# A change to a kernel

A Trainium2 kernel in raw Bass. Each change is traced through the code before it is run; then its result is given, and at the end why.

## The inputs

From the reference program:

~~~python
kernel_name = 'mk_audio_tower_d1_tok_aud1d1024_r4_da87fd'
~~~

The reference program's inputs, by name, type and shape:

~~~text
x: float32 [32, 1024]
L0_tok_W_h: float32 [512, 32]
L0_tok_b_h: float32 [512]
L0_tok_W_o: float32 [256, 512]
L0_tok_b_o: float32 [256]
L0_tok_W_r: float32 [256, 32]
L0_tok_b_r: float32 [256]
L0_attn_Wq: float32 [16, 16]
L0_attn_Wk: float32 [16, 16]
L0_attn_Wv: float32 [16, 16]
L0_attn_W_out: float32 [256, 256]
L0_attn_b_out: float32 [256]
L0_ffn_w_freq_real: float32 [256, 256]
L0_ffn_w_freq_imag: float32 [256, 256]
L0_ffn_bias: float32 [256]
~~~

## The kernel

This version passes the check below. Parts that the changes do not touch are left out, as marked.

~~~python
from contextlib import ExitStack
import concourse.bass as bass
import numpy as np
from concourse import mybir
F32 = mybir.dt.float32
BF16 = mybir.dt.bfloat16
F32R = mybir.dt.float32r
ALU = mybir.AluOpType
ACT = mybir.ActivationFunctionType
AX_X = mybir.AxisListType.X
P = 128
BATCH, LENGTH = 32, 1024
PATCH = 16
TOK = LENGTH // PATCH
# ... lines 15 to 18 left out
NC = HID // P
D = 256
HEADS, HD = 16, 16
T = BATCH * TOK // P
# ... lines 23 to 25 left out
QUADS = 4
AWAKE_FIRST, AWAKE_NEXT = 8, 2
WHOLE_ON = 14
WHOLE_SIDE = 14
EPS = 1e-5
def launch_constants():
    k = np.arange(P)[:, None].astype(np.float64)
    n = np.arange(D)[None, :].astype(np.float64)
    cosine = np.cos(2 * np.pi * k * n / D)
    sine = np.sin(2 * np.pi * k * n / D)
# ... lines 36 to 51 stand in the diff
FOLDED = np.concatenate([np.arange(P), [P], np.arange(D - 1, P, -1)])
def audio_tower_kernel(nc, a, out):
    with ExitStack() as ctx:
        def sb(name, shape, dtype=F32):
            return ctx.enter_context(nc.sbuf_tensor(name, shape, dtype))
        def sem(name):
            return ctx.enter_context(nc.semaphore(name))
# ... lines 59 to 65 stand in the diff
        br = sb("br", [P, HALF])
# ... lines 67 to 90 left out
        cols = sb("cols", [P, 4, P])
# ... lines 92 to 99 left out
        fbias_bc = sb("fbias_bc", [P, D])
# ... lines 101 to 107 left out
        h_all = sb("h_all", [P, T, D])
# ... lines 109 to 111 left out
        rstd1 = sb("rstd1", [P, T])
        shift1 = sb("shift1", [P, T])
# ... lines 114 to 134 stand in the diff
        sideT = sb("sideT", [P, D])
        side_hi = sb("side_hi", [P, D], F32R)
# ... lines 137 to 164 stand in the diff
            sem("x_placed"), sem("x_rest_set"), sem("x_late_placed"), sem("x_late_rest_set"))
# ... lines 166 to 174 left out
        halfway_done, halfway_copied, mixw_done, mix_split = (
            sem("halfway_done"), sem("halfway_copied"), sem("mixw_done"), sem("mix_split"))
# ... lines 177 to 180 left out
        h_copied, hb_done, stats1_done, mv1_done, ve1_done, rstd1_done, shift1_done = (
            sem("h_copied"), sem("hb_done"), sem("stats1_done"), sem("mv1_done"), sem("ve1_done"),
            sem("rstd1_done"), sem("shift1_done"))
# ... lines 184 to 197 stand in the diff
        value_led, mix_led = sem("value_led"), sem("mix_led")
        value_kept = sem("value_kept")
        mix_kept = sem("mix_kept")
        pv_done, on_set = sem("pv_done"), sem("on_set")
        proj_done, h2_done = sem("proj_done"), sem("h2_done")
        stats2_done, mv2_done, ve2_done, rstd2_done = sem("stats2_done"), sem("mv2_done"), sem("ve2_done"), sem("rstd2_done")
        h2b_done, freq_done, y_set = sem("h2b_done"), sem("freq_done"), sem("y_set")
# ... lines 205 to 209 left out
        def first(t, n):
# ... lines 211 to 216 stand in the diff
        W_SLOTS = (slice(1, 6, 2), slice(2, 5, 2), slice(0, 1))
        x_slots = x_terms[:, :, 0:STACK].rearrange("p t (n f) -> p t n f", f=TERM)
        w_slots = w_terms[:, :, 0:STACK].rearrange("p c (n f) -> p c n f", f=TERM)
        block = ctx.enter_context(nc.Block())
        @block.sync
        def _(sp):
            sp.dma_start(xs[:, 0:HEAD, :], x_tok[:, 0:HEAD, :]).then_inc(x_loaded, 16)
            sp.dma_start(bh[:], a["b_h"].rearrange("(p c) -> p c", p=P)).then_inc(bh_loaded, 16)
            sp.dma_start(wo_raw[:], a["W_o"].rearrange("(c p) i -> p c i", p=P)).then_inc(wo_loaded, 16)
            sp.dma_start(wf_raw[:, NC:, :], a["W_r"].rearrange("(p c) f -> p c f", p=P)).then_inc(wr_loaded, 16)
            sp.dma_start(br[:], a["b_r"].rearrange("(p c) -> p c", p=P)).then_inc(br_loaded, 16)
            sp.dma_start(bo[:], a["b_o"].rearrange("(p c) -> p c", p=P)).then_inc(br_loaded, 16)
            for i, name in enumerate(("Wq", "Wk", "Wv")):
                sp.dma_start(wqk[:, i, :], a[name]).then_inc(wqk_loaded, 16)
            sp.dma_start(xs[:, HEAD:, :], x_tok[:, HEAD:, :]).then_inc(x_late_loaded, 16)
# ... lines 232 to 238 stand in the diff
                sp.dma_start(dst[:], a[name].rearrange("(c p) n -> p c n", p=P)).then_inc(freq_loaded, 16)
            sp.dma_start(cosine[:], a["cosine"]).then_inc(freq_loaded, 16)
            sp.dma_start(sine[:], a["sine"]).then_inc(freq_loaded, 16)
            sp.dma_start(fbias_bc[:], a["bias"].partition_broadcast(P)).then_inc(bias_loaded, 16)
# ... lines 243 to 266 stand in the diff
        def _(act):
            act.dma_start(wf_raw[:, 0:NC, :], a["W_h"].rearrange("(p c) f -> p c f", p=P)).then_inc(wh_loaded, 16)
            act.dma_start(ident[:], a["identity"]).then_inc(ident_loaded, 16)
            act.wait_ge(const_set, 1)
            nc.scalar.activation(warm[:], half_neg[:, 0:1], ACT.Silu)
# ... lines 272 to 283 left out
            def silu(t, par):
# ... lines 285 to 288 left out
                if at(t, 1):
                    act.wait_ge(wo_turned, 2)
                    nc.scalar.activation(wo_hi[:, 2:4, :].rearrange("p c n -> p (c n)"), bank[WO_BANK[1]][:],
                                         ACT.Copy).then_inc(wo_copied, 1)
                nc.scalar.activation(bank[HID_BANK[par]][:], bank[HID_BANK[par]][:], ACT.Silu).then_inc(silu_done, 1)
            def copy_h(t, par):
                act.wait_ge(mix_done, t + 1)
                nc.scalar.activation(tile_of(h_all, t), bank[MIX_BANK[par]][:, 0:D], ACT.Copy).then_inc(h_copied, 1)
# ... lines 297 to 299 left out
            silu(2, 0)
# ... lines 301 to 318 stand in the diff
                    nc.scalar.activation(pT[:, j, :], bank[j][:, D:2 * D], ACT.Exp).then_inc(exp_done, 1)
# ... lines 320 to 331 stand in the diff
            def lead_mix_weights():
                act.wait_ge(mixw_done, HALF)
                nc.scalar.activation(mix_hi[:].rearrange("p c n -> p (c n)"), bank[MIXW_BANK][:], ACT.Copy,
                                     scale=1.0 / D).then_inc(mix_led, 1)
# ... lines 336 to 347 stand in the diff
                if i + 1 < T:
# ... lines 349 to 354 stand in the diff
                                     ACT.Copy).then_inc(value_kept, 1)
            for t in range(3, T):
                silu(t, t % 2)
                if t == T // 2 + 1:
                    copy_xT(0)
# ... lines 360 to 363 left out
                if t == T // 2 + 4:
                    copy_xT(1)
                if t == T - 2:
                    copy_q(1)
                if t == T - 1:
# ... lines 369 to 375 stand in the diff
            exponent(0)
# ... lines 377 to 381 left out
        def _(pool):
            nc.gpsimd.memset(half_neg[:], -0.5).then_inc(const_set, 1)
            nc.gpsimd.memset(w_terms[:, :, STACK:P], 0.0).then_inc(const_set, 1)
# ... lines 385 to 421 left out
            nc.gpsimd.tensor_copy(wrep[:].rearrange("p i (r d) -> p i r d", d=HD),
                                  wqk[:].unsqueeze(2).to_broadcast([HD, 3, P // HD, HD])).then_inc(reps_set, 1)
            nc.gpsimd.tensor_copy(erep[:].rearrange("p (r d) -> p r d", d=HD),
                                  ident[0:HD, 0:HD].unsqueeze(1).to_broadcast([HD, P // HD, HD])).then_inc(reps_set, 1)
            pool.wait_ge(x_late_loaded, 16)
            place_late(0, xs[:, HEAD:, :])
            late_remainder(0, xs[:, HEAD:, :])
# ... lines 429 to 437 stand in the diff
            nc.gpsimd.tensor_tensor(rows[:, 2, :], fi[:, 0, :], fi[:, 1, :], ALU.add).then_inc(rows_set, 1)
# ... lines 439 to 445 left out
            for i in range(2):
                nc.gpsimd.tensor_tensor(cols[:, i, 1:P], rows[:, i, 1:P], rows[:, i, P + 1:D], ALU.add)
                nc.gpsimd.tensor_copy(cols[:, i, 0:1], rows[:, i, 0:1]).then_inc(cols_set, 1)
            for i in range(2):
                nc.gpsimd.tensor_tensor(cols[:, 2 + i, 1:P], rows[:, 2 + i, P + 1:D], rows[:, 2 + i, 1:P],
                                        ALU.subtract)
                nc.gpsimd.tensor_copy(cols[:, 2 + i, 0:1], rows[:, i, P:P + 1]).then_inc(cols_set, 1)
            pool.wait_ge(bias_loaded, 32)
            def inv_std1(g):
                tiles = slice(GROUP * g, GROUP * (g + 1))
# ... lines 456 to 493 stand in the diff
                if t >= 1:
                    pool.wait_ge(freq_done, t)
                nc.gpsimd.tensor_tensor(side_lo[:], sideT[:], side_hi[:].bitcast(F32), ALU.subtract).then_inc(side_lo_set, 1)
# ... lines 497 to 500 left out
            def split_on(t):
                pool.wait_ge(on_hi_set, t + 1)
# ... lines 503 to 525 stand in the diff
            for t in range(1, 5):
                residual_bias(t)
# ... lines 528 to 535 stand in the diff
            for t in range(T // 2, EARLY):
                residual_bias(t)
            normalize(3)
# ... lines 539 to 548 left out
        @block.vector
# ... lines 550 to 557 stand in the diff
                                      src[:, 0:NC, :].unsqueeze(2).to_broadcast([P, NC, n, TERM])).then_inc(wh_placed, 1)
# ... lines 559 to 565 left out
            nc.vector.tensor_reduce(wb[:, 0:NC, PATCH], wf_raw[:, 0:NC, PATCH:], AX_X, ALU.add).then_inc(wh_set, 1)
# ... lines 567 to 599 left out
            nc.vector.tensor_copy(wr_termsT[:].rearrange("f (p c) -> f c p", c=HALF),
# ... lines 601 to 607 stand in the diff
                nc.vector.tensor_tensor(wv_blocks[:], bank[4][:, P:2 * P], blocks[:], ALU.mult).then_inc(small_copied, 1)
# ... lines 609 to 654 left out
                                        ALU.subtract).then_inc(value_copied, 1)
# ... lines 656 to 666 stand in the diff
            for t in range(3, T):
# ... lines 668 to 681 left out
                if t == 7:
                    mean_shift(0)
# ... lines 684 to 690 stand in the diff
                if t in (10, 11):
# ... lines 692 to 699 left out
                if t == T - 1:
# ... lines 701 to 709 stand in the diff
            def split_max(t):
                dve.wait_ge(max_done, QUADS * (t + 1))
                if t >= 1:
                    dve.wait_ge(max_turned, t)
                nc.vector.tensor_copy(max_terms[:, :, 0:4], rowmax).then_inc(max_hi_set, 1)
# ... lines 715 to 744 stand in the diff
                    dve.wait_ge(h2b_done, t - 1)
                dve.wait_ge(hb_done, t + 1)
                dve.wait_ge(proj_done, t + 1)
                nc.vector.tensor_tensor(h2[t % 2][:], bank[PROJ_BANK][:, 0:D], hb_all[:, t, :], ALU.add).then_inc(h2_done, 1)
            def variance2(t):
                dve.wait_ge(h2_done, t + 1)
                nc.vector.bn_stats(stats2[:], h2[t % 2][:]).then_inc(stats2_done, 1)
                dve.wait_ge(stats2_done, t + 1)
                if t >= 1:
# ... lines 754 to 761 stand in the diff
                    split_x(i + 3)
                if i + 2 < T:
# ... lines 764 to 774 stand in the diff
            split_x(2)
# ... lines 776 to 779 left out
            for j in range(QUADS):
# ... lines 781 to 788 stand in the diff
                for t in range(t0, t0 + n):
                    last = pe.transpose(bank16[to][:, (t - t0) * P:(t - t0 + 1) * P], x_terms[:, t, :], ident16[:])
                last.then_inc(turned, 1)
            def turn_wo(g):
                for c in (2 * g, 2 * g + 1):
                    for k in range(HALF):
                        at0 = (c % 2) * D + k * P
                        last = pe.transpose(bank[WO_BANK[g]][:, at0:at0 + P], wo_raw[:, k, bass.ds(c, P, step=NC)], ident[:])
# ... lines 797 to 807 left out
            for c in range(NC):
                last = pe.transpose(bank16[0][:, c * P:(c + 1) * P], w_terms[:, c, :], ident16[:])
            last.then_inc(w_turned, 1)
            keep_awake(AWAKE_NEXT)
            def hidden(t, par):
                if not first(t, 2):
                    pe.wait_ge(lo_done, t - 1)
                for c in range(NC):
                    last = pe.matmul(bank[HID_BANK[par]][:, c * P:(c + 1) * P], w_termsT[:, c * P:(c + 1) * P],
# ... lines 817 to 860 left out
            for c in range(HALF):
                last = pe.transpose(bank16[WR_BANK][:, c * P:(c + 1) * P], w_terms[:, NC + c, :], ident16[:])
# ... lines 863 to 866 left out
            def turn_wout():
                pe.wait_ge(wout_loaded, 16)
                for c in range(HALF):
                    for k in range(HALF):
                        last = pe.transpose(bank[2 + c][:, k * P:(k + 1) * P], wout_raw[:, k, c * P:(c + 1) * P], ident[:])
                    last.then_inc(wout_turned, 1)
            def scores_inputs(t):
# ... lines 874 to 879 stand in the diff
                            rows32 = slice(32 * j, 32 * j + 32)
                            last = pe.matmul(bank[j][TOK * b:TOK * b + TOK, half * P:(half + 1) * P],
                                             qT[t % 3][rows32, half, TOK * b:TOK * b + TOK],
                                             xzT[t % 3][rows32, 2 * half + b, :, :].rearrange("p e k -> p (e k)"),
                                             start=True, stop=True)
                            if half == HALF - 1 and b == 1:
                                last.then_inc(scores_done, 1)
            def keyed_scores(t):
                for half in range(HALF):
                    for b in range(2):
                        for j in range(QUADS):
                            rows32 = slice(32 * j, 32 * j + 32)
                            at0 = D + half * P + TOK * b
                            pe.matmul(bank[j][:, at0:at0 + TOK],
                                      xzT[t % 3][rows32, 2 * half + b, :, :].rearrange("p e k -> p (e k)"),
                                      qT[t % 3][rows32, half, TOK * b:TOK * b + TOK],
                                      start=(half == 0 and b == 0), stop=False, skip_group_check=True)
            def take_max(t):
                pe.wait_ge(max_copied, t + 1)
                if t == 0:
                    pe.wait_ge(minus_set, 1)
                for half in range(HALF):
                    for j in range(QUADS):
                        rows32 = slice(32 * j, 32 * j + 32)
                        last = pe.matmul(bank[j][:, D + half * P:D + (half + 1) * P], minus_rows[rows32, half, :],
                                         maxT[rows32, :], start=False, stop=(half == HALF - 1), skip_group_check=True)
                        if half == HALF - 1:
                            last.then_inc(keyed_done, 1)
            def turn_max(t):
# ... lines 909 to 937 stand in the diff
                if t == 0:
                    pe.wait_ge(mix_split, 1)
                if t >= 1:
                    pe.wait_ge(y_set, t)
                if t >= WHOLE_SIDE:
                    for half in range(HALF):
                        last = pe.matmul(bank[FREQ_BANK][:, D:2 * D], sideT[:, half * P:(half + 1) * P], mix_whole[:, half, :],
                                         start=(half == 0), stop=(half == HALF - 1))
                    last.then_inc(freq_done, 1)
                    return
                for half in range(HALF):
                    for w in (mix_hi, mix_lo):
                        pe.matmul(bank[FREQ_BANK][:, D:2 * D], side_hi[:, half * P:(half + 1) * P], w[:, half, :],
                                  start=(half == 0 and w is mix_hi), stop=False)
                pe.wait_ge(side_lo_set, t + 1)
                for half in range(HALF):
                    last = pe.matmul(bank[FREQ_BANK][:, D:2 * D], side_lo[:, half * P:(half + 1) * P], mix_hi[:, half, :],
                                     start=False, stop=(half == HALF - 1))
                last.then_inc(freq_done, 1)
            def project(t):
                if t == 0:
                    pe.wait_ge(mix_kept, 1)
                if t >= WHOLE_ON:
                    pe.wait_ge(on_set, t + 1)
                    for half in range(HALF):
                        last = pe.matmul(bank[PROJ_BANK][:, 0:D], onT[:, half, :], value_whole[:, half, :],
                                         start=(half == 0), stop=(half == HALF - 1))
                    last.then_inc(proj_done, 1)
                    return
                pe.wait_ge(on_hi_set, t + 1)
                for half in range(HALF):
                    for w in (value_hi, value_lo):
                        pe.matmul(bank[PROJ_BANK][:, 0:D], on_hi[:, half, :], w[:, half, :],
                                  start=(half == 0 and w is value_hi), stop=False)
                pe.wait_ge(on_lo_set, t + 1)
                for half in range(HALF):
                    last = pe.matmul(bank[PROJ_BANK][:, 0:D], on_lo[:, half, :], value_hi[:, half, :],
                                     start=False, stop=(half == HALF - 1))
# ... lines 976 to 985 stand in the diff
                pe.wait_ge(x_lo_set, t + 1)
                if t == 0:
                    pe.wait_ge(score_split, 1)
                out_q = bank[QUERY_BANK][:, D:2 * D]
                pe.matmul(out_q, score_hi[:], x_hi[:], start=True, stop=False)
                pe.matmul(out_q, score_lo[:], x_hi[:], start=False, stop=False)
                pe.matmul(out_q, score_hi[:], x_lo[:], start=False, stop=True).then_inc(q_done, 1)
# ... lines 993 to 997 left out
            def rows_spectrum(c):
                pe.wait_ge(cols_set, 4)
                half = bank[HALFWAY_BANK][:, c * D:(c + 1) * D]
                pe.matmul(half, cols[:, 2 * c, :], cosine[:], start=True, stop=False)
                pe.matmul(half, cols[:, 2 * c + 1, :], sine[:], start=False, stop=True).then_inc(halfway_done, 1)
# ... lines 1003 to 1007 left out
# ... lines 1008 to 1030 stand in the diff
                    weigh(i + 1)
            for t in range(2, T):
# ... lines 1033 to 1054 left out
                if t == T - 1:
# ... lines 1056 to 1059 left out
                    scores(0)
# ... lines 1061 to 1064 left out
                if t == 7:
# ... lines 1066 to 1073 stand in the diff
    "L0_attn_W_out": "W_out", "L0_attn_b_out": "b_out", "L0_ffn_w_freq_real": "wr", "L0_ffn_w_freq_imag": "wi",
# ... lines 1075 to 1093 left out
~~~

## The check

Each version is built for the chip and then run in the instruction-level simulator with its race detector on. The run must end, and the outputs must be finite and agree with the reference within bounds. A version can fail by a data race, a semaphore race, a deadlock, NaN or inf, wrong values, a read of memory that it has not written, or a refusal by the build. The simulator fills memory that was never written with NaN and refuses most reads of bytes that still belong to an earlier tile. The race detector takes semaphore waits and drains, with what follows from them, as order. Queue order serves between TensorE's matmuls and transposes, except in the row-tile case below; on another engine it does not order a compute instruction's write after an earlier compute instruction's read, whatever the distance. It also counts as data races, when nothing orders them, two engines on one PSUM bank and 32-partition quadrant, reads included; two matmuls from different row tiles of one tiling mode into one bank and quadrant; and two Pool instructions in which different Q7 cores both read or both write the same 16 partitions, the cores being counted from each operand's start partition. A wait on an engine's compute instruction covers its earlier compute instructions. Most reads of SBUF or PSUM bytes last written under another tensor's name are refused, padding included.

## Change 1, to the kernel above

~~~diff
--- before.py
+++ after.py
@@ -36,16 +36,14 @@
     sine[0] = np.cos(np.pi * n[0])
     r = np.arange(P)
     head_blocks = (r[:, None] // HD == r[None, :] // HD).astype(np.float32)
-    parity = (np.stack([r // HD % 2, r // HD % 2, r // TOK, r // TOK], 1) == [0, 1, 0, 1]).astype(np.float32)
+    parity = (r[:, None] // HD % 2 == np.arange(2)).astype(np.float32)
     head_of = 2 * np.arange(HALF)[:, None] + np.arange(P)[None, :] // TOK
     minus_rows = np.where((r[:, None, None] % 32 < 8) & (r[:, None, None] % 4 == head_of[None]), -1.0, 0.0).astype(np.float32)
-    pair_ones = (r[:, None] // TOK == np.arange(32)[None, :] // HD).astype(np.float32)
     return {
         "identity": np.eye(P, dtype=np.float32),
         "head_blocks": head_blocks,
         "parity": parity,
         "minus_rows": minus_rows,
-        "pair_ones": pair_ones,
         "cosine": cosine.astype(np.float32),
         "sine": sine.astype(np.float32),
     }
@@ -59,7 +57,7 @@
         ident = sb("ident", [P, P])
         ident16 = sb("ident16", [P, P], BF16)
         blocks = sb("blocks", [P, P])
-        parity = sb("parity_sb", [P, 4])
+        parity = sb("parity_sb", [P, 2])
         cosine = sb("cosine_sb", [P, D])
         sine = sb("sine_sb", [P, D])
         bh = sb("bh", [P, NC])
@@ -114,21 +112,20 @@
         half_neg = sb("half_neg", [P, T])
         warm = sb("warm", [P, 1])
         idle_rows = sb("idle_rows", [P, HID], BF16)
-        xh = [sb(f"xh{i}", [P, D]) for i in range(2)]
-        xblk = [sb(f"xblk{i}", [P, 2, D]) for i in range(2)]
+        xh = [sb(f"xh{i}", [P, D]) for i in range(3)]
+        xblk = [sb(f"xblk{i}", [P, 2, 2 * QUADS, 2 * HD]) for i in range(2)]
         x_hi = sb("x_hi", [P, D], F32R)
         x_lo = sb("x_lo", [P, D], F32R)
         xzT = [sb(f"xzT{i}", [P, 2 * HALF, 2, TOK]) for i in range(3)]
         qT = [sb(f"qT{i}", [P, HALF, P]) for i in range(3)]
         minus_raw = sb("minus_raw", [P, HALF, P])
         minus_rows = sb("minus_rows_sb", [P, HALF, P], F32R)
-        pair_ones = sb("pair_ones_sb", [P, 32])
         max_terms = sb("max_terms", [P, QUADS, 32], F32R)
         maxT = sb("maxT", [P, P], F32R)
         pT = sb("pT", [P, QUADS, D])
-        sumsT = sb("sumsT", [P, D])
-        inv_sum = sb("inv_sum", [P, D // 32, 2])
-        inv_rows = sb("inv_rows", [P, D])
+        weighedT = sb("weighedT", [P, 2, D // 32, 32])
+        inv_sum = sb("inv_sum", [P, 2, D // 32])
+        on_rows = sb("on_rows", [P, D // 32, 2, HD])
         onT = sb("onT", [P, HALF, P])
         on_hi = sb("on_hi", [P, HALF, P], F32R)
         on_lo = sb("on_lo", [P, HALF, P], F32R)
@@ -137,28 +134,32 @@
         side_lo = sb("side_lo", [P, D], F32R)
         hb_all = sb("hb_all", [P, T, D])
         h2 = [sb(f"h2_{i}", [P, D]) for i in range(2)]
-        h2b = [sb(f"h2b{i}", [P, D]) for i in range(2)]
+        h2b = [sb(f"h2b{i}", [P, D]) for i in range(3)]
         stats2 = sb("stats2", [P, 6])
         mv2 = sb("mv2", [P, 2])
         ve2 = sb("ve2", [P, 1])
-        rstd2 = [sb(f"rstd2_{i}", [P, 1]) for i in range(2)]
+        rstd2 = [sb(f"rstd2_{i}", [P, 1]) for i in range(3)]
         y = [sb(f"y{i}", [P, D]) for i in range(2)]
-        bank = [ctx.enter_context(nc.psum_tensor(f"bank{i}", [P, 512], F32)) for i in range(8)]
+        score_banks = ctx.enter_context(nc.psum_tensor("score_banks", [P, QUADS, 512], F32))
+        bank = [score_banks[:, j, :] for j in range(QUADS)]
+        bank.append(ctx.enter_context(nc.psum_tensor("bank4", [P, 512], F32)))
+        weighed = ctx.enter_context(nc.psum_tensor("weighed", [P, 2, 512], F32))
+        bank += [weighed[:, 0, :], weighed[:, 1, :], ctx.enter_context(nc.psum_tensor("bank7", [P, 512], F32))]
         bank16 = [b[:].bitcast(BF16) for b in bank]
         HID_BANK, MIX_BANK = (0, 1), (6, 5)
         WO_BANK = (2, 3)
         WR_BANK = 7
         VALUE_BANK, HALFWAY_BANK, MIXW_BANK = 2, 3, 7
-        X_BANK, PV_BANK, MAX_BANK, PROJ_BANK = 4, 5, 6, 7
-        FREQ_BANK, SIDE_BANK, QUERY_BANK = PROJ_BANK, MAX_BANK, X_BANK
-        rowmax = bank[MAX_BANK][:, P:P + 4 * QUADS].rearrange("p (j h) -> p j h", h=4)
+        PV_BANK = (5, 6)
+        QUERY_BANK, SIDE_BANK, MAX_BANK, PROJ_BANK, FREQ_BANK = 4, 4, PV_BANK[1], 7, 7
+        rowmax = score_banks[:, :, 0:4]
         bh_loaded, br_loaded = sem("bh_loaded"), sem("br_loaded")
         x_loaded, x_late_loaded = sem("x_loaded"), sem("x_late_loaded")
         wh_loaded, wr_loaded, wo_loaded = sem("wh_loaded"), sem("wr_loaded"), sem("wo_loaded")
         ident_loaded, att_loaded, wout_loaded, freq_loaded, bias_loaded = (
             sem("ident_loaded"), sem("att_loaded"), sem("wout_loaded"), sem("freq_loaded"), sem("bias_loaded"))
         idle_set = sem("idle_set")
-        const_set, zeros_set, ident16_set = sem("const_set"), sem("zeros_set"), sem("ident16_set")
+        const_set, blocks_set, ident16_set = sem("const_set"), sem("blocks_set"), sem("ident16_set")
         wh_set, wr_set, wh_placed, wr_placed, wh_rest_set, wr_rest_set = (
             sem("wh_set"), sem("wr_set"), sem("wh_placed"), sem("wr_placed"), sem("wh_rest_set"), sem("wr_rest_set"))
         x_placed, x_rest_set, x_late_placed, x_late_rest_set = (
@@ -184,14 +185,13 @@
         xh_set, x1_turned, xT_copied, xzT_copied = sem("xh_set"), sem("x1_turned"), sem("xT_copied"), sem("xzT_copied")
         x_lo_set = sem("x_lo_set")
         score_led, score_split = sem("score_led"), sem("score_split")
-        xblk_same = sem("xblk_same")
-        xblk_crossed = [sem("xblk_crossed0"), sem("xblk_crossed1")]
+        xblk_placed = [sem("xblk_placed0"), sem("xblk_placed1")]
         q_done, q_copied = sem("q_done"), sem("q_copied")
         scores_done, max_done, max_turned, max_copied = (
             sem("scores_done"), sem("max_done"), sem("max_turned"), sem("max_copied"))
         max_hi_set, max_lo_set = sem("max_hi_set"), sem("max_lo_set")
         keyed_done, exp_done = sem("keyed_done"), sem("exp_done")
-        sums_turned, inv_done, inv_spread = sem("sums_turned"), sem("inv_done"), sem("inv_spread")
+        pv_turned, inv_done, on_divided = sem("pv_turned"), sem("inv_done"), sem("on_divided")
         side_turned, side_copied = sem("side_turned"), sem("side_copied")
         side_hi_set, side_lo_set = sem("side_hi_set"), sem("side_lo_set")
         on_hi_set, on_lo_set = sem("on_hi_set"), sem("on_lo_set")
@@ -211,6 +211,8 @@
             return isinstance(t, int) and t < n
         def at(i, n):
             return isinstance(i, int) and i == n
+        def turned_x(t):
+            return bank[4][:, 0:D] if t < 3 else bank[PV_BANK[0]][:, D:2 * D]
         def has(t):
             return not isinstance(t, int) or 0 <= t < T
         X_SLOTS = (slice(0, 3), slice(3, 5), slice(5, 6))
@@ -232,7 +234,6 @@
             sp.dma_start(blocks[:], a["head_blocks"]).then_inc(att_loaded, 16)
             sp.dma_start(parity[:], a["parity"]).then_inc(att_loaded, 16)
             sp.dma_start(minus_raw[:], a["minus_rows"]).then_inc(att_loaded, 16)
-            sp.dma_start(pair_ones[:], a["pair_ones"]).then_inc(att_loaded, 16)
             sp.dma_start(wout_raw[:], a["W_out"].rearrange("(c p) i -> p c i", p=P)).then_inc(wout_loaded, 16)
             sp.dma_start(bout_bc[:], a["b_out"].partition_broadcast(P)).then_inc(bias_loaded, 16)
             for name, dst in (("wr", fr), ("wi", fi)):
@@ -243,24 +244,23 @@
             def store(t):
                 sp.wait_ge(y_set, t + 1)
                 sp.dma_start(out_tok[:, t, :], y[t % 2][:]).then_inc(y_stored[t % 2], 16)
-            def place_crossed(t):
+            def place(t):
                 sp.wait_ge(xh_set, t + 1)
                 if t >= 2:
                     sp.wait_ge(pv_done, t - 1)
+                heads = xh[t % 3][:].rearrange("p (g e d) -> p g e d", e=2, d=HD)
                 for b in range(2):
-                    e = 1 - b
-                    sp.dma_start(
-                        xblk[t % 2][TOK * e:TOK * e + TOK, b, :].rearrange("p (g e d) -> p g e d", e=2, d=HD)[:, :, e, :],
-                        xh[t % 2][TOK * b:TOK * b + TOK, :].rearrange("p (g e d) -> p g e d", e=2, d=HD)[:, :, e, :]
-                    ).then_inc(xblk_crossed[t % 2], 16)
-            sp.wait_ge(zeros_set, 2)
-            place_crossed(0)
-            place_crossed(1)
-            for i in range(T + 1):
+                    for e in range(2):
+                        sp.dma_start(xblk[t % 2][TOK * e:TOK * e + TOK, b, :, 0:HD],
+                                     heads[TOK * b:TOK * b + TOK, :, e, :]).then_inc(xblk_placed[t % 2], 16)
+            sp.wait_ge(blocks_set, 2)
+            place(0)
+            place(1)
+            for i in range(T + 3):
                 if i + 2 < T:
-                    place_crossed(i + 2)
-                if i >= 1:
-                    store(i - 1)
+                    place(i + 2)
+                if i >= 3:
+                    store(i - 3)
             for par in range(2):
                 sp.wait_ge(y_stored[par], 16 * (T // 2))
         @block.scalar
@@ -301,18 +301,20 @@
             copy_h(1, 1)
             def copy_xT(t):
                 act.wait_ge(x1_turned, t + 1)
-                nc.scalar.activation(x_hi[:], bank[X_BANK][:, 0:D], ACT.Copy).then_inc(xT_copied, 1)
+                nc.scalar.activation(x_hi[:], turned_x(t), ACT.Copy).then_inc(xT_copied, 1)
             def copy_xzT(t):
                 for e in range(2):
-                    nc.scalar.activation(xzT[t % 3][:, :, e, :], bank[X_BANK][:, 0:D].rearrange("p (g k) -> p g k", k=TOK),
+                    nc.scalar.activation(xzT[t % 3][:, :, e, :], turned_x(t).rearrange("p (g k) -> p g k", k=TOK),
                                          ACT.Copy, scale=parity[:, e:e + 1]).then_inc(xzT_copied, 1)
             def copy_q(t):
                 act.wait_ge(q_done, t + 1)
+                if t >= 4:
+                    act.wait_ge(side_turned, t - 3)
                 nc.scalar.activation(qT[t % 3][:].rearrange("p a t -> p (a t)"), bank[QUERY_BANK][:, D:2 * D],
                                      ACT.Copy).then_inc(q_copied, 1)
             def copy_max(t):
                 act.wait_ge(max_turned, t + 1)
-                nc.scalar.activation(maxT[:], bank[MAX_BANK][:, 0:P], ACT.Copy).then_inc(max_copied, 1)
+                nc.scalar.activation(maxT[:], bank[MAX_BANK][:, D:D + P], ACT.Copy).then_inc(max_copied, 1)
             def exponent(t):
                 for j in range(QUADS):
                     act.wait_ge(keyed_done, QUADS * t + j + 1)
@@ -320,12 +322,12 @@
             def copy_side(t):
                 act.wait_ge(side_turned, t + 1)
                 if t < WHOLE_SIDE:
-                    nc.scalar.activation(side_hi[:], bank[SIDE_BANK][:, D:2 * D], ACT.Copy).then_inc(side_hi_set, 1)
+                    nc.scalar.activation(side_hi[:], bank[SIDE_BANK][:, 0:D], ACT.Copy).then_inc(side_hi_set, 1)
                 if t >= 1 and t - 1 < WHOLE_SIDE:
                     act.wait_ge(side_lo_set, t)
                 elif t >= 1:
                     act.wait_ge(freq_done, t)
-                nc.scalar.activation(sideT[:], bank[SIDE_BANK][:, D:2 * D], ACT.Copy).then_inc(side_copied, 1)
+                nc.scalar.activation(sideT[:], bank[SIDE_BANK][:, 0:D], ACT.Copy).then_inc(side_copied, 1)
             def lead_on(t):
                 act.wait_ge(on_set, t + 1)
                 nc.scalar.activation(on_hi[:], onT[:], ACT.Copy).then_inc(on_hi_set, 1)
@@ -336,12 +338,11 @@
                 nc.scalar.activation(mix_whole[:].rearrange("p c n -> p (c n)"), bank[MIXW_BANK][:], ACT.Copy,
                                      scale=1.0 / D).then_inc(mix_kept, 1)
             def step(i):
+                if i + 3 < T:
+                    copy_xT(i + 3)
                 if i + 1 < T:
                     copy_max(i + 1)
-                if i >= 1:
-                    copy_side(i - 1)
                 if i + 3 < T:
-                    copy_xT(i + 3)
                     copy_xzT(i + 3)
                 if i < WHOLE_ON:
                     lead_on(i)
@@ -349,6 +350,8 @@
                     exponent(i + 1)
                 if i + 3 < T:
                     copy_q(i + 3)
+                if i >= 1:
+                    copy_side(i - 1)
             def keep_value_weights():
                 act.wait_ge(value_copied, 1)
                 nc.scalar.activation(value_whole[:].rearrange("p c n -> p (c n)"), bank[VALUE_BANK][:],
@@ -369,7 +372,7 @@
                     copy_xT(2)
                 copy_h(t - 1, (t - 1) % 2)
             nc.scalar.activation(warm[:], half_neg[:, 0:1], ACT.Exp)
-            act.wait_ge(att_loaded, 64)
+            act.wait_ge(att_loaded, 48)
             copy_xzT(2)
             copy_h(T - 1, 1)
             copy_max(0)
@@ -429,9 +432,8 @@
             place_late(1, x_late_rest[0][:])
             late_remainder(1, x_late_rest[0][:])
             place_late(2, x_late_rest[1][:])
-            pool.wait_ge(att_loaded, 64)
+            pool.wait_ge(att_loaded, 48)
             nc.gpsimd.tensor_copy(minus_rows[:], minus_raw[:]).then_inc(minus_set, 1)
-            pool.wait_ge(zeros_set, 2)
             pool.wait_ge(freq_loaded, 64)
             nc.gpsimd.tensor_tensor(rows[:, 0, :], fr[:, 0, :], fr[:, 1, :], ALU.add).then_inc(rows_set, 1)
             nc.gpsimd.tensor_tensor(rows[:, 1, :], fi[:, 0, :], fi[:, 1, :], ALU.subtract).then_inc(rows_set, 1)
@@ -456,38 +458,27 @@
                 pool.wait_ge(ve1_done, g + 1)
                 nc.gpsimd.tensor_tensor(rstd1[:, tiles], ve1[:, tiles], half_neg[:, tiles],
                                         ALU.pow).then_inc(rstd1_done, 1)
-            def place_same(t):
-                pool.wait_ge(xh_set, t + 1)
-                if t >= 2:
-                    pool.wait_ge(pv_done, t - 1)
-                for b in range(2):
-                    last = nc.gpsimd.tensor_scalar(
-                        xblk[t % 2][:, b, :].rearrange("p (g e d) -> p g e d", e=2, d=HD)[:, :, b, :],
-                        xh[t % 2][:].rearrange("p (g e d) -> p g e d", e=2, d=HD)[:, :, b, :],
-                        parity[:, 2 + b:3 + b], 1.0, ALU.mult, ALU.mult)
-                last.then_inc(xblk_same, 1)
             def residual_bias(t):
                 pool.wait_ge(h_copied, t + 1)
                 nc.gpsimd.tensor_tensor(hb_all[:, t, :], h_all[:, t, :], bout_bc[:], ALU.add).then_inc(hb_done, 1)
             def inv_std2(t):
                 pool.wait_ge(mv2_done, t + 1)
                 nc.gpsimd.tensor_scalar(ve2[:], mv2[:, 1:2], EPS, None, ALU.add).then_inc(ve2_done, 1)
-                if t >= 2:
-                    pool.wait_ge(y_set, t - 1)
+                if t >= 3:
+                    pool.wait_ge(y_set, t - 2)
                 pool.wait_ge(ve2_done, t + 1)
-                nc.gpsimd.tensor_tensor(rstd2[t % 2][:], ve2[:], half_neg[:, 0:1], ALU.pow).then_inc(rstd2_done, 1)
+                nc.gpsimd.tensor_tensor(rstd2[t % 3][:], ve2[:], half_neg[:, 0:1], ALU.pow).then_inc(rstd2_done, 1)
             def add_bias(t):
-                if t >= 2:
-                    pool.wait_ge(y_set, t - 1)
+                if t >= 3:
+                    pool.wait_ge(y_set, t - 2)
                 pool.wait_ge(h2_done, t + 1)
-                nc.gpsimd.tensor_tensor(h2b[t % 2][:], h2[t % 2][:], fbias_bc[:], ALU.add).then_inc(h2b_done, 1)
+                nc.gpsimd.tensor_tensor(h2b[t % 3][:], h2[t % 2][:], fbias_bc[:], ALU.add).then_inc(h2b_done, 1)
             def normalize(t):
                 pool.wait_ge(shift1_done, t // GROUP + 1)
-                if t >= 2:
-                    pool.wait_ge(x1_turned, t - 1)
-                    pool.wait_ge(xblk_same, t - 1)
-                    pool.wait_ge(xblk_crossed[t % 2], 32 * (t // 2))
-                nc.gpsimd.tensor_scalar(xh[t % 2][:], h_all[:, t, :], rstd1[:, t:t + 1], shift1[:, t:t + 1],
+                if t >= 3:
+                    pool.wait_ge(x1_turned, t - 2)
+                    pool.wait_ge(xblk_placed[(t - 3) % 2], 64 * ((t - 3) // 2 + 1))
+                nc.gpsimd.tensor_scalar(xh[t % 3][:], h_all[:, t, :], rstd1[:, t:t + 1], shift1[:, t:t + 1],
                                         ALU.mult, ALU.add).then_inc(xh_set, 1)
             def split_side(t):
                 pool.wait_ge(side_copied, t + 1)
@@ -503,23 +494,29 @@
                 if t >= 1:
                     pool.wait_ge(proj_done, t)
                 nc.gpsimd.tensor_tensor(on_lo[:], onT[:], on_hi[:].bitcast(F32), ALU.subtract).then_inc(on_lo_set, 1)
+            def divide(t):
+                pool.wait_ge(inv_done, t + 1)
+                nc.gpsimd.tensor_tensor(on_rows[:].rearrange("p c e d -> p e c d"), weighedT[:, :, :, 0:HD],
+                                        inv_sum[:].unsqueeze(3).to_broadcast([P, 2, D // 32, HD]),
+                                        ALU.mult).then_inc(on_divided, 1)
             def step(i):
-                if i + 2 < T:
-                    place_same(i + 2)
                 if i == 0:
                     split_mix_weights()
-                if 1 <= i <= WHOLE_SIDE:
-                    split_side(i - 1)
+                if 2 <= i <= WHOLE_SIDE + 1:
+                    split_side(i - 2)
+                if i < WHOLE_ON:
+                    divide(i)
+                if 1 <= i < T:
+                    add_bias(i - 1)
                 if i < WHOLE_ON:
                     split_on(i)
+                if i + 4 < T:
+                    normalize(i + 4)
+                if 1 <= i < T:
+                    inv_std2(i - 1)
                 if i == T:
                     add_bias(i - 1)
                     inv_std2(i - 1)
-                elif i >= 1:
-                    inv_std2(i - 1)
-                    add_bias(i - 1)
-                if i + 4 < T:
-                    normalize(i + 4)
             EARLY = T // 2 + 2
             residual_bias(0)
             inv_std1(0)
@@ -528,8 +525,6 @@
             normalize(0)
             residual_bias(5)
             normalize(1)
-            place_same(0)
-            place_same(1)
             residual_bias(6)
             residual_bias(7)
             normalize(2)
@@ -550,8 +545,8 @@
         def _(dve):
             nc.vector.memset(idle_rows[:], 0.0).then_inc(idle_set, 1)
             for i in range(2):
-                nc.vector.memset(xblk[i][:], 0.0).then_inc(zeros_set, 1)
-            nc.vector.memset(max_terms[:].bitcast(F32), 0.0).then_inc(zeros_set, 1)
+                nc.vector.memset(xblk[i][:], 1.0).then_inc(blocks_set, 1)
+            nc.vector.memset(max_terms[:].bitcast(F32), 0.0).then_inc(blocks_set, 1)
             def place_wh(part, src):
                 n = len(range(*W_SLOTS[part].indices(TERMS)))
                 nc.vector.tensor_copy(w_slots[:, 0:NC, W_SLOTS[part], :],
@@ -601,7 +596,7 @@
                                   bank16[WR_BANK][:, 0:D].rearrange("f (c p) -> f c p", c=HALF)).then_inc(wr_copied, 1)
             remainder(1, 1)
             def copy_small():
-                dve.wait_ge(att_loaded, 64)
+                dve.wait_ge(att_loaded, 48)
                 dve.wait_ge(small_done, 2)
                 nc.vector.scalar_tensor_tensor(score_w[:], bank[4][:, 0:P], float(D) ** -0.5, blocks[:],
                                                ALU.mult, ALU.mult).then_inc(small_copied, 1)
@@ -656,11 +651,11 @@
             def copy_xzT(t):
                 dve.wait_ge(xT_copied, t + 1)
                 for e in range(2):
-                    nc.vector.tensor_scalar(xzT[t][:, :, e, :], bank[X_BANK][:, 0:D].rearrange("p (g k) -> p g k", k=TOK),
+                    nc.vector.tensor_scalar(xzT[t][:, :, e, :], turned_x(t).rearrange("p (g k) -> p g k", k=TOK),
                                             parity[:, e:e + 1], None, ALU.mult).then_inc(xzT_copied, 1)
             def split_x(t):
                 dve.wait_ge(xzT_copied, 2 * (t + 1))
-                nc.vector.tensor_tensor(x_lo[:], bank[X_BANK][:, 0:D], x_hi[:].bitcast(F32),
+                nc.vector.tensor_tensor(x_lo[:], turned_x(t), x_hi[:].bitcast(F32),
                                         ALU.subtract).then_inc(x_lo_set, 1)
             remainder(2, 0)
             h_stats(0)
@@ -684,7 +679,7 @@
                     lead_value_weights()
                 if t == 8:
                     split_value_weights()
-                    dve.wait_ge(att_loaded, 64)
+                    dve.wait_ge(att_loaded, 48)
                 if t == 9:
                     copy_xzT(0)
                     split_x(0)
@@ -701,9 +696,7 @@
                     mean_shift(1)
             def maximum(t, j):
                 dve.wait_ge(scores_done, QUADS * t + j + 1)
-                if t == 0:
-                    dve.wait_ge(h_copied, T - 1)
-                else:
+                if t >= 1:
                     dve.wait_ge(exp_done, QUADS * (t - 1) + j + 1)
                 nc.vector.tensor_reduce(rowmax[:, j, :], bank[j][:, 0:D].rearrange("p (h k) -> p h k", k=TOK),
                                         AX_X, ALU.max).then_inc(max_done, 1)
@@ -715,30 +708,35 @@
                 dve.wait_ge(max_hi_set, t + 1)
                 nc.vector.tensor_tensor(max_terms[:, :, 4:8], rowmax, max_terms[:, :, 0:4].bitcast(F32),
                                         ALU.subtract).then_inc(max_lo_set, 1)
+            def invert(t):
+                dve.wait_ge(pv_done, t + 1)
+                if t >= 1:
+                    dve.wait_ge(on_divided, t)
+                nc.vector.transpose(weighedT[:].rearrange("p e c r -> p e (c r)"), weighed[:, :, 0:D]).then_inc(pv_turned, 1)
+                dve.wait_ge(pv_turned, t + 1)
+                nc.vector.reciprocal(inv_sum[:], weighedT[:, :, :, HD]).then_inc(inv_done, 1)
             def divide(t):
-                dve.wait_ge(pv_done, t + 1)
-                nc.vector.transpose(sumsT[:], bank[PV_BANK][:, D:2 * D]).then_inc(sums_turned, 1)
-                dve.wait_ge(sums_turned, t + 1)
-                nc.vector.reciprocal(inv_sum[:], sumsT[:].rearrange("p (c e d) -> p c e d", e=2, d=HD)[:, :, :, 0]
-                                     ).then_inc(inv_done, 1)
                 dve.wait_ge(inv_done, t + 1)
-                nc.vector.transpose(inv_rows[:].rearrange("p (c e d) -> p (c e) d", e=2, d=HD),
-                                    inv_sum[:].rearrange("p c e -> p (c e)").unsqueeze(2).to_broadcast([P, D // HD, HD])
-                                    ).then_inc(inv_spread, 1)
-                dve.wait_ge(inv_spread, t + 1)
+                if t == WHOLE_ON:
+                    dve.wait_ge(on_set, t)
+                nc.vector.tensor_tensor(on_rows[:].rearrange("p c e d -> p e c d"), weighedT[:, :, :, 0:HD],
+                                        inv_sum[:].unsqueeze(3).to_broadcast([P, 2, D // 32, HD]),
+                                        ALU.mult).then_inc(on_divided, 1)
+            def turn_on(t):
+                dve.wait_ge(on_divided, t + 1)
                 if t >= 1 and t - 1 < WHOLE_ON:
                     dve.wait_ge(on_lo_set, t)
                 elif t >= 1:
                     dve.wait_ge(proj_done, t)
-                nc.vector.tensor_tensor(onT[:].rearrange("p a t -> p (a t)"), bank[PV_BANK][:, 0:D],
-                                        inv_rows[:], ALU.mult).then_inc(on_set, 1)
+                nc.vector.transpose(onT[:].rearrange("p a t -> p (a t)"),
+                                    on_rows[:].rearrange("p c e d -> p (c e d)")).then_inc(on_set, 1)
             def finish(t):
                 dve.wait_ge(h2b_done, t + 1)
                 dve.wait_ge(rstd2_done, t + 1)
                 if t >= 2:
                     dve.wait_ge(y_stored[t % 2], 16 * (t // 2))
                 dve.wait_ge(freq_done, t + 1)
-                nc.vector.scalar_tensor_tensor(y[t % 2][:], bank[FREQ_BANK][:, D:2 * D], rstd2[t % 2][:], h2b[t % 2][:],
+                nc.vector.scalar_tensor_tensor(y[t % 2][:], bank[FREQ_BANK][:, D:2 * D], rstd2[t % 3][:], h2b[t % 3][:],
                                                ALU.mult, ALU.add).then_inc(y_set, 1)
             def residual(t):
                 if t >= 2:
@@ -754,8 +752,14 @@
                     dve.wait_ge(ve2_done, t)
                 nc.vector.bn_aggr(mv2[:], stats2[:]).then_inc(mv2_done, 1)
             def step(i):
-                if i < T:
+                invert(i)
+                if i >= WHOLE_ON:
                     divide(i)
+                if i >= 1:
+                    residual(i - 1)
+                if i >= 3:
+                    finish(i - 3)
+                turn_on(i)
                 if i >= 1:
                     variance2(i - 1)
                 if i + 3 < T:
@@ -764,11 +768,7 @@
                     for j in range(QUADS):
                         maximum(i + 2, j)
                     split_max(i + 2)
-                if i < T:
-                    residual(i)
-                if i >= 1:
-                    finish(i - 1)
-            dve.wait_ge(zeros_set, 3)
+            dve.wait_ge(blocks_set, 3)
             for j in range(QUADS):
                 maximum(0, j)
             split_max(0)
@@ -781,8 +781,13 @@
                 maximum(1, j)
             split_max(1)
             mean_shift(3)
-            for i in range(T + 1):
+            for i in range(T):
                 step(i)
+            finish(T - 3)
+            residual(T - 1)
+            finish(T - 2)
+            variance2(T - 1)
+            finish(T - 1)
         @block.tensor
         def _(pe):
             def turn_stacks(t0, n, to, turned):
@@ -874,6 +879,8 @@
                 pe.wait_ge(xzT_copied, 2 * (t + 1))
                 pe.wait_ge(q_copied, t + 1)
             def scores(t):
+                if t >= 1:
+                    pe.wait_ge(max_lo_set, t)
                 for half in range(HALF):
                     for b in range(2):
                         for j in range(QUADS):
@@ -909,29 +916,29 @@
                 pe.wait_ge(max_lo_set, t + 1)
                 if t == 0:
                     pe.wait_ge(h_copied, T - 1)
-                pe.transpose(bank[MAX_BANK][:, 0:P], max_terms[:].rearrange("p j r -> p (j r)").bitcast(F32),
+                else:
+                    pe.wait_ge(pv_turned, t)
+                pe.transpose(bank[MAX_BANK][:, D:D + P], max_terms[:].rearrange("p j r -> p (j r)").bitcast(F32),
                              ident[:]).then_inc(max_turned, 1)
             def turn_side(t):
                 pe.wait_ge(h2_done, t + 1)
                 for half in range(HALF):
-                    last = pe.transpose(bank[SIDE_BANK][:, D + half * P:D + (half + 1) * P],
+                    last = pe.transpose(bank[SIDE_BANK][:, half * P:(half + 1) * P],
                                         h2[t % 2][:, half * P:(half + 1) * P], ident[:])
                 last.then_inc(side_turned, 1)
             def weigh(t):
                 pe.wait_ge(exp_done, QUADS * (t + 1))
-                pe.wait_ge(xblk_same, t + 1)
-                pe.wait_ge(xblk_crossed[t % 2], 32 * (t // 2 + 1))
+                pe.wait_ge(xblk_placed[t % 2], 64 * (t // 2 + 1))
                 if t == 0:
                     pe.wait_ge(h_copied, T)
-                for j in range(QUADS):
-                    pe.matmul(bank[PV_BANK][32 * j:32 * j + 32, D:2 * D], pair_ones[:], pT[:, j, :], start=True, stop=True)
                 for half in range(HALF):
                     for b in range(2):
                         cols = slice(half * P + TOK * b, half * P + TOK * (b + 1))
-                        for j in range(QUADS):
-                            last = pe.matmul(bank[PV_BANK][32 * j:32 * j + 32, cols],
-                                             xblk[t % 2][:, b, half * P + 32 * j:half * P + 32 * j + 32],
-                                             pT[:, j, cols], start=True, stop=True)
+                        for e in range(2):
+                            for j in range(QUADS):
+                                last = pe.matmul(bank[PV_BANK[e]][32 * j:32 * j + 32, cols],
+                                                 xblk[t % 2][TOK * e:TOK * e + TOK, b, QUADS * half + j, :],
+                                                 pT[TOK * e:TOK * e + TOK, j, cols], start=True, stop=True)
                 last.then_inc(pv_done, 1)
             def mix_freq(t):
                 pe.wait_ge(side_copied, t + 1)
@@ -976,10 +983,12 @@
                 last.then_inc(proj_done, 1)
             def turn_x(t):
                 pe.wait_ge(xh_set, t + 1)
-                if t >= 1:
+                if 1 <= t < 3:
                     pe.wait_ge(q_copied, t)
+                if t >= 3:
+                    pe.wait_ge(pv_turned, t - 2)
                 for half in range(HALF):
-                    last = pe.transpose(bank[X_BANK][:, half * P:(half + 1) * P], xh[t % 2][:, half * P:(half + 1) * P],
+                    last = pe.transpose(turned_x(t)[:, half * P:(half + 1) * P], xh[t % 3][:, half * P:(half + 1) * P],
                                         ident[:])
                 last.then_inc(x1_turned, 1)
             def query(t):
@@ -1008,23 +1017,23 @@
             def step(i):
                 if 0 <= i + 2 < T:
                     scores_inputs(i + 2)
+                    scores(i + 2)
+                if 3 <= i + 3 < T:
+                    turn_x(i + 3)
+                if 0 <= i + 1 < T:
+                    turn_max(i + 1)
+                    keyed_scores(i + 1)
+                    take_max(i + 1)
+                if i >= 2:
+                    mix_freq(i - 2)
+                if 0 <= i + 3 < T:
+                    query(i + 3)
                 if i >= 1:
                     turn_side(i - 1)
-                if 0 <= i + 1 < T:
-                    turn_max(i + 1)
-                if 3 <= i + 3 < T:
-                    turn_x(i + 3)
-                if 0 <= i + 2 < T:
-                    scores(i + 2)
-                if 0 <= i + 1 < T:
-                    keyed_scores(i + 1)
-                    take_max(i + 1)
-                if i >= 1:
+                if i == T - 1:
                     mix_freq(i - 1)
-                if 0 <= i < T:
+                if i >= 0:
                     project(i)
-                if 0 <= i + 3 < T:
-                    query(i + 3)
                 if i == -1:
                     cols_spectrum(1)
                 if 0 <= i + 1 < T:
@@ -1066,8 +1075,10 @@
                     for c in range(2):
                         rows_spectrum(c)
             cols_spectrum(0)
-            for i in range(-1, T + 1):
+            for i in range(-1, T):
                 step(i)
+            turn_side(T - 1)
+            mix_freq(T - 1)
 _INS = {
     "x": "x", "L0_tok_W_h": "W_h", "L0_tok_b_h": "b_h", "L0_tok_W_o": "W_o", "L0_tok_b_o": "b_o",
     "L0_tok_W_r": "W_r", "L0_tok_b_r": "b_r", "L0_attn_Wq": "Wq", "L0_attn_Wk": "Wk", "L0_attn_Wv": "Wv",
~~~

### Trace

**Step 1. Hunks in order.**
- Constants: `parity` shrinks to [P,2]; `pair_ones` goes.
- Buffers: `xh`, `h2b` and `rstd2` get three slots; `xblk` becomes [P,2,8,32]; `weighedT`, `inv_sum` and `on_rows` are new.
- PSUM: `score_banks` is banks 0-3, `weighed` is 5-6, bank 4 holds query and side, bank 7 projection and frequency. `rowmax` moves into `score_banks[:, :, 0:4]`, max to bank 6 upper half, `turned_x` to bank 5 upper half from t=3.
- Semaphores: `blocks_set`, `xblk_placed`, `pv_turned`, `on_divided` replace older ones; `att_loaded` waits fall to 48.
- SP: four placement DMAs per tile; stores run three behind.
- ACT, Pool, DVE and PE: steps reordered; frequency and finish run later.

**Step 2. Space and loads.** PSUM is 8192+2048+4096+2048 = 16384 B per partition, exactly eight banks. Three `att_loaded` DMAs give 48, which matches the waits. SBUF growth is a few KiB, largely offset by removed buffers; the total cannot be formed.

**Step 3. Is `xblk` complete before `weigh`?** The memset of 1.0 increments `blocks_set`, and SP waits for 2 before placing. Each DMA moves [64,8,16] on both sides. Four DMAs give 64, as in `64 * (t // 2 + 1)`. `place(t+2)` waits for `pv_done` t+1, and `weigh(t)` had already waited for the earlier count, so a later DMA cannot fill that count. For t=5, `normalize` waits for `x1_turned` 3 and `xblk_placed[0]` 128, which frees slot 2.

**Step 4. Row tiles and arithmetic.** In `weigh`, row tile e writes only `PV_BANK[e]`, so two row tiles never meet in one bank. Rows 0-15 are values, 16-31 are sums. The 32-block transpose gives `weighedT[32j+q, e, c, r]` with the sum at r=16. `on_rows` orders (c,e,d), and the second transpose yields feature 32j+16e+d. The layout is right. The multiply needs three free dimensions, within the three-dimension patterns the Trainium skill gives for the two-tensor form.

**Step 5. Score banks.** `maximum(i+2,j)` could meet `keyed_scores(i+1)` in bank j. It waits for `exp_done` 4(i+1)+j+1, which follows the keyed matmuls. `scores(i+3)` waits for `max_lo_set` i+3, so `split_max(i+2)` has read `rowmax`. Group flags: the first keyed matmul clears the bank bits after `scores`, and the later keyed matmuls build only on keyed columns.

**Step 6. Banks 5 and 6.** `turn_x(i+3)` and `turn_max(i+1)` wait for `pv_turned` i+1, after the DVE transpose. `query(i+3)` waits for `x_lo_set`, which follows every read of `turned_x`, before `weigh(i+1)` writes bank 5. `take_max` waits for `max_copied`, closing bank 6. `x_hi` is overwritten only after `x1_turned`, which covers the earlier query on PE.

**Step 7. Bank 4.** Can `turn_side(i-1)` write while ACT reads the query? `copy_q(i+3)` waits for `side_turned` i. At i=1, t=4, it waits for 1. At step 2, `mix_freq(0)` waits for `side_copied` 1 before `query(5)`. At i=13, `scores_inputs(15)` supplies `q_copied` 16. These accesses are ordered.

**Step 8. Division handoff.** Pool divides for 0..13, DVE for 14 and 15. `divide(14)` waits for `on_set` 14, behind `on_divided` 14, so increments are ordered. Between `turn_on(14)` and `divide(15)`, the `stats2_done` wait in `variance2(13)` covers the read. `invert(t)` waits for `on_divided` t before overwriting `weighedT` and `inv_sum`.

**Step 9. Deadlock?** At a middle trip i=5, PE needs `max_lo_set` 7 from DVE step 4, `pv_turned` 6 from `invert(5)`, and `side_lo_set` 4 from Pool step 5's first action. `mix_freq(3)` needs `y_set` 3 from `finish(2)` ahead of `turn_on(5)`. No cycle appears. At the tail, `mix_freq(14)` needs `finish(13)`, and `mix_freq(15)` needs `finish(14)`; both are issued in time.

**Step 10. Bank 7.** Projection uses columns 0:D and frequency D:2D of the same bank. DVE `residual(i-1)` reads it in DVE step i, while PE now runs `mix_freq(i-2)` in PE step i before `turn_side(i-1)`, the instruction that waits for `h2_done` i. For i≥3, `pe.wait_ge(y_set, t)` with t=i-2 requires `finish(i-3)`, issued after `residual(i-1)`, so the read is covered.

**Step 11. The first frequency trip, i=2.** `mix_freq(0)` waits for `side_copied` 1 and `mix_split` 1; the `y_set` wait starts at t≥1, and DVE step 2 has no `finish`. The concurrent access is `residual(1)`: `nc.vector.tensor_tensor(h2[t % 2][:], bank[PROJ_BANK][:, 0:D], ...)`, released by `proj_done` 2 from PE step 1. Does another PE wait imply its end?
- `scores(4)` needs `max_lo_set` 4, from DVE step 1.
- `turn_x(5)` and `turn_max(3)` need `pv_turned` 3, the transpose at the start of DVE step 2, ahead of `residual(1)`.
- `xh_set` 6 comes from Pool step 1. `take_max(3)` needs `max_copied` 4, whose ACT chain returns to PE.
- `side_copied` 1 descends from `residual(0)`. `side_lo_set` 1, awaited between matmuls, concerns tile 0 and lies behind Pool step 1.

None descends from `h2_done` 2. The old order had `turn_side(t)` ahead of `mix_freq(t)`, and that gave the cover. PE can therefore write bank 7, all quadrants, with nothing ordering DVE's read. Disjoint columns do not help: the Trainium skill's PSUM page says two engines on one bank and quadrant collide whatever the address.

**Step 12. Other bank 7 pairs.** `project(i)` waits through `on_set` for `turn_on(i)`, after `residual(i-1)` and `finish(i-3)`. `mix_freq(14)` and `mix_freq(15)` have `y_set` cover. Only the first trip is open.

**Step 13. Weighing.** Layout, counts and progress hold. The unordered pair is `residual(1)` against `mix_freq(0)` in bank 7. Typical timing may separate them, yet no wait does, so a detector working from semaphore order should report a data race there. The remaining doubt is whether an order through omitted lines exists, though the printed step bodies show none.

Verdict before the run: it fails with a data race (chance of passing: 24 in 100).

### Result

The version failed with a data race.

~~~text
PsumBankConflict: PSUM bank conflict (core 0): PE WRITE(bank7) and the earlier DVE READ(bank7) both use PSUM bank 7, partitions 0-31, and nothing orders them: the earlier instruction is DVE instruction #138 and engine PE is only synchronized with DVE instructions through #136.
Prior Instruction I-1344 : DVE TensorTensor wait:S[proj_done]>=2 out=[dt.float32@h2_1_set:[[256, 128], [1, 256]]] in=[dt.float32@bank7_set:[[512, 128], [1, 256]], dt.float32@hb_all_set+256:[[4096, 128], [1, 256]]] op=AluOpType.add  update:S[h2_done]++1
Current Instruction I-2687 :  PE Matmult wait:S[mix_split]>=1 out=[dt.float32@bank7_set+256:[[512, 128], [1, 256]]] in=[dt.float32r@mix_hi_set:[[512, 128], [1, 256]], dt.float32r@side_hi_set:[[256, 128], [1, 128]]] start_tensor_calc=True stop_tensor_calc=False tile_size=(128, 128) tile_position=(0, 0) 
~~~

## Trying a fix

Step 11 found it. DVE #138 is `residual(1)`, reading `bank7` after `proj_done` 2; PE, synchronized only through #136, starts `mix_freq(0)`. The repair can supply `h2_done` 2 before that first matmul, because `y_set` begins at t=1; later trips already have cover.

~~~diff
--- before.py
+++ after.py
@@ -945,4 +945,5 @@
                 if t == 0:
                     pe.wait_ge(mix_split, 1)
+                    pe.wait_ge(h2_done, 2)
                 if t >= 1:
                     pe.wait_ge(y_set, t)
~~~

The added wait puts `residual(1)` before the first write by `mix_freq(0)`. It should not deadlock: `residual(1)` needs `project(1)`, and the `invert(2)` ahead of it needs `weigh(2)`, both in PE step 1, while its `hb_done` belongs to the prologue. Counts and space stay as they are. The remaining risk is a later fault that the stopped run did not reach, though a recount of banks 4 to 7 and the tail finds none. Chance of passing: 84 in 100.

The patched version failed with a data race.

~~~text
RaceCondition: Single-core race (core 0)
WRITE(ve2) without proper synchronization with prior op READ(ve2) which is Pool instruction #158, but this WRITE is only synchronized with Pool instructions through #157.
Prior Instruction I-1033 :  PL TensorTensor wait:S[ve2_done]>=13 out=[dt.float32@rstd2_0_set:[[1, 128], [1, 1]]] in=[dt.float32@ve2_set:[[1, 128], [1, 1]], dt.float32@half_neg_set:[[16, 128], [1, 1]]] op=AluOpType.pow  update:S[rstd2_done]++1
Current Instruction I-1041 :  PL TensorScalarPtr wait:S[mv2_done]>=14 out=[dt.float32@ve2_set:[[1, 128], [1, 1]]] in=[dt.float32@mv2_set+1:[[2, 128], [1, 1]], 0.00001] op0=AluOpType.add reverse0=False op1=AluOpType.bypass reverse1=False apply_transpose=False is_tensor_scalar_addr=False is_scalar_tensor_tensor=False is_tensor_tensor_scan=False negate_second_output=False  update:S[ve2_done]++1
~~~

### A second try, on top of the first

The first fault is gone: no bank 7 conflict shows, and another that it hid does. The message pairs the read of `ve2` by the `pow` of `inv_std2(12)`, waiting for `ve2_done` 13, with the write in `inv_std2(13)`, waiting for `mv2_done` 14. Formerly `variance2(t)` followed `finish(t - 1)`, which waited for `rstd2_done` t. Change 1 put `finish(i - 3)` there, so `mv2_done` 14 carries only `rstd2_done` 12. Through i=13, `split_on(i)` covered the read: its `on_hi_set` descends from `on_divided` i+1, a later Pool instruction. From i=14 DVE divides, so t=13, 14 and 15 are open. A repair must order the previous `pow` before each `ve2` write. Waiting for `rstd2_done` t inside `inv_std2` serves all three and keeps the late `finish`.

~~~diff
--- before.py
+++ after.py
@@ -464,4 +464,6 @@
             def inv_std2(t):
                 pool.wait_ge(mv2_done, t + 1)
+                if t >= 1:
+                    pool.wait_ge(rstd2_done, t)
                 nc.gpsimd.tensor_scalar(ve2[:], mv2[:, 1:2], EPS, None, ALU.add).then_inc(ve2_done, 1)
                 if t >= 3:
~~~

`rstd2_done` t comes from the `pow` of `inv_std2(t - 1)`, earlier in Pool's own queue, so the wait must be satisfiable and closes all three open trips. It changes no count and no space. Other single buffers at the tail, such as `mv2`, `stats2`, `on_rows`, `weighedT` and `onT`, recount as ordered. What remains is a pair behind left-out lines or a late fault in the last trips, which the stopped run did not show. Chance of passing: 87 in 100.

The patched version passed the check.

The run confirms both waits together under the check, though not on a chip. They order both pairs. The first try's "the tail finds none" was false: `ve2` was open. The second cause's "t=13, 14 and 15 are open" is false for 15: `variance2(15)` follows `finish(14)`, which waits for `rstd2_done` 15, so two trips were open, not "all three".

## Why change 1 failed

The check and the Trainium skill's PSUM page decide the first fault: two engines on one bank and quadrant conflict even in disjoint columns. Before the change, `turn_side(i-1)` stood ahead of `mix_freq(i-1)` with its `h2_done` wait, and `project(i)` came after. On a chip an overlap gives `PSUM_COLLISION` (status 1004) and mostly wrong data for the reader.

The check decides the second: on Pool, queue order does not put a write after an earlier read.

The trace in hindsight. The forecast of a data race was right, and step 11 decided it.

Step 1 is false where it calls `inv_sum` new: the buffer was there before with shape [P, D // 32, 2], and the change only reorders its dimensions. It decided nothing.

Step 2 is false where it says "largely offset by removed buffers". `xh`, `h2b`, `weighedT` and `on_rows` add 1024 + 1024 + 2048 + 1024 = 5120 B per partition. `sumsT`, `inv_rows` and `pair_ones` free 1024 + 1024 + 128 = 2176 B, so about 2.9 KiB net is added. It decided nothing.

Step 13 is incomplete where it names one unordered pair. The write of `ve2` after the previous trip's read was unordered too, at t = 13 and t = 14, as the second run showed for the first of them. Step 8 noted that Pool's division ends at tile 13, but the trace did not ask what else that division had ordered.

The first result settles step 13's doubt about an order through omitted lines: none exists for the bank 7 pair.

To carry over. When a matmul moves ahead of a transpose whose semaphore wait also covered another engine's read of its PSUM bank, look for a new cover on each trip, above all the first, where `if t >= 1` waits are absent. When a wait moves to a later trip, or work moves to another engine for the last trips, check which single buffers the old waits had covered.
